# A change to a kernel

A Trainium2 kernel in raw Bass. Each change is traced through the code before it is run; then its result is given, and at the end why.

## The inputs

From the reference program:

~~~python
kernel_name = 'mk_gps_d1_gnn_r32_b9fa19'
~~~

The reference program's inputs, by name, type and shape:

~~~text
x: float32 [3125, 256]
src: int32 [50000]
dst: int32 [50000]
L0_gnn_W: float32 [256, 256]
L0_gnn_att_src: float32 [8, 32]
L0_gnn_att_dst: float32 [8, 32]
L0_gnn_bias: float32 [256]
L0_gnn_W_res: float32 [256, 256]
L0_gnn_ln1_g: float32 [256]
L0_gnn_ln1_b: float32 [256]
L0_gnn_ln2_g: float32 [256]
L0_gnn_ln2_b: float32 [256]
L0_gnn_ffn_w1: float32 [256, 1024]
L0_gnn_ffn_b1: float32 [1024]
L0_gnn_ffn_w2: float32 [1024, 256]
L0_gnn_ffn_b2: float32 [256]
L0_mix_t: float32 [4]
L0_mix_w_qkv: float32 [256, 384]
L0_mix_mem_kv: float32 [2, 4, 32, 4]
L0_mix_w_out: float32 [128, 256]
L0_mix_b_out: float32 [256]
L0_mix_g_out: float32 [256]
L0_mix_g_pre: float32 [256]
L0_ffn_Wr: float32 [256, 8]
L0_ffn_br: float32 [8]
L0_ffn_ln_g: float32 [8, 256]
L0_ffn_ln_b: float32 [8, 256]
L0_ffn_W1: float32 [8, 256, 1024]
L0_ffn_b1: float32 [8, 1024]
L0_ffn_W2: float32 [8, 1024, 256]
L0_ffn_b2: float32 [8, 256]
~~~

## The kernel

This version passes the check below. Parts that the changes do not touch are left out, as marked.

~~~python
from contextlib import ExitStack
import concourse.bass as bass
from concourse import mybir
P = 128
F32 = mybir.dt.float32
BF16 = mybir.dt.bfloat16
I32 = mybir.dt.int32
ALU = mybir.AluOpType
ACT = mybir.ActivationFunctionType
AX_X = mybir.AxisListType.X
RMAX = bass.bass_isa.ReduceOp.max
N = 3125
E = 50000
D = 256
KT = D // P
TILES = -(-N // P)
NP = TILES * P
FULL = N // P
REST = N - FULL * P
GH, GHD = 8, 32
MH, MHD, MEM = 4, 32, 4
MC = MH * MHD
# ... lines 23 to 26 left out
JG = 4
EG = JG * P
GROUPS = -(-E // EG)
GFULL = E // EG
GREST = E - GFULL * EG
ITEMS = GROUPS + TILES - 1
RING = 3
GRING = 4
# ... lines 35 to 40 left out
LAST, OWN, NEXT = range(3)
NEED_BITS, NEED_PER = ITEMS.bit_length(), GRING
NEED = -(-GROUPS // NEED_PER) * NEED_PER
BACK, FIELDS = 2, 4
BLOCK_BITS = (TILES - 1).bit_length()
WORDS = ITEMS + 2
# ... lines 47 to 52 stand in the diff
    def __init__(self, w1h, w1l, w2h, w2l):
        self.w1h, self.w1l, self.w2h, self.w2l = w1h, w1l, w2h, w2l
class Chain:
    def __init__(self, eng, sem, n=0):
        self.eng, self.sem, self.n = eng, sem, n
# ... lines 58 to 61 left out
def by_pairs(eng, lo, hi, body):
    pairs = (hi - lo) // 2
    if pairs:
        with eng.Fori(0, pairs) as m:
            body(m * 2 + lo, lo % 2)
            body(m * 2 + (lo + 1), (lo + 1) % 2)
    if (hi - lo) % 2:
        body(hi - 1, (hi - 1) % 2)
# ... lines 70 to 73 left out
def field(nc, eng, word, at, top):
    return within(nc, eng, (word >> at) & ((1 << top.bit_length()) - 1), top)
# ... lines 76 to 80 left out
def after(eng, sem, n):
    if not (isinstance(n, int) and n <= 0):
        eng.wait_ge(sem, n)
def row_on_all(v):
    return v.rearrange("(a d) -> a d", a=1).to_broadcast([P, v.shape[0]])
def setup_and_nodes(nc, k, a):
    with ExitStack() as own, nc.Block() as block:
        def sb(name, shape, dt=F32):
            return own.enter_context(nc.sbuf_tensor(name, shape, dt))
        def ps(name, shape):
            return own.enter_context(nc.psum_tensor(name, shape, F32))
        def sem(name):
            return own.enter_context(nc.semaphore(name))
# ... lines 94 to 96 left out
        gbias = sb("gbias", [P, D])
        att = sb("att", [P, 2, D])
        g1c = sb("g1c", [P, 3, KT])
# ... lines 100 to 105 stand in the diff
        start_b = sb("start_b", [P, 1])
        cnt_sb = sb("cnt_sb", [P, TILES + 1])
        step_b = sb("step_b", [P, P])
        mask_g = sb("mask_g", [P, 1])
        need_f = sb("need_f", [1, NEED])
        need_i = sb("need_i", [1, NEED], I32)
        weight = sb("weight", [P, FIELDS])
# ... lines 113 to 121 left out
        an = sb("an", [P, 2, D])
# ... lines 123 to 133 left out
        kexp_t = sb("kexp_t", [P, 2, P])
# ... lines 135 to 138 left out
        qmax = sb("qmax", [P, TILES * MH])
        qsum = sb("qsum", [P, TILES * MH])
        ps_a = [ps(f"ps_a{i}", [P, KT, P]) for i in range(2)]
# ... lines 142 to 147 stand in the diff
            sem(n) for n in ("s_edge_f", "s_edge_t", "s_edge_out", "s_below", "s_cnt", "s_steps", "s_items"))
        s_dve, s_scale, s_an, s_bn, s_ta, s_tb, s_at, s_bt, s_hr, s_qkv, s_hr_out, s_qkv_out = (
            sem(n) for n in ("s_dve", "s_scale", "s_an", "s_bn", "s_ta", "s_tb", "s_at", "s_bt", "s_hr", "s_qkv",
                             "s_hr_out", "s_qkv_out"))
        s_nodes, s_gmax, s_gall, s_zself, s_wself, s_kmax, s_kexp, s_kt, s_kt_out, s_ctx = (
            sem(n) for n in ("s_nodes", "s_gmax", "s_gall", "s_zself", "s_wself", "s_kmax", "s_kexp", "s_kt",
                             "s_kt_out", "s_ctx"))
        s_var, s_root = sem("s_var"), sem("s_root")
        s_ctx_n, s_ctx_t, s_ctx_to, s_cw, s_q0, s_q1, s_act = (
# ... lines 157 to 170 stand in the diff
            sp.dma_start(wout[:], a.m_wout).then_inc(s_w, 16)
            for n, v in enumerate((a.ln1_g, a.ln1_b, a.m_gpre)):
                sp.dma_start(g1c[:, n, :], cols(v)).then_inc(s_row, 16)
# ... lines 174 to 179 left out
            sp.dma_start(k.rows_in.rearrange("(t p) d -> p t d", p=P),
                         zero_row[:].unsqueeze(1).to_broadcast([P, MOE_STEPS * WIDE, D])).then_inc(s_zeroed, 16)
            sp.wait_ge(s_edge_f, 1)
            sp.dma_start(k.dst_f, edge_f[0:GROUPS, 1, :]).then_inc(s_dstf, 16)
            sp.wait_ge(s_qkv_out, TILES)
            sp.dma_start(keys[:, N:N + MEM], a.m_mem[0].rearrange("h d m -> (h d) m")).then_inc(s_memkv, 16)
            sp.dma_start(vals[REST:REST + MEM, FULL, 0:MC], a.m_mem[1].rearrange("h d m -> m (h d)")).then_inc(s_memkv, 16)
            sp.wait_ge(s_nodes, 1)
# ... lines 188 to 192 left out
        def _(pool):
            nc.gpsimd.memset(edge_i[:, 0, :], 0).then_inc(s_clear, 1)
            nc.gpsimd.memset(edge_i[:, 1, :], NP + P).then_inc(s_clear, 1)
            nc.gpsimd.memset(k.acc[:, FULL, :], 0.0).then_inc(s_clear, 1)
            nc.gpsimd.iota(k.pidx[:], pattern=[[0, 1]], base=0, channel_multiplier=1,
                           allow_small_or_imprecise_dtypes=True).then_inc(s_iota, 1)
            nc.gpsimd.iota(k.iota_n[:], pattern=[[1, NP]], base=0, channel_multiplier=0,
                           allow_small_or_imprecise_dtypes=True).then_inc(s_iota, 1)
            nc.gpsimd.iota(k.node_id[:], pattern=[[P, TILES]], base=0, channel_multiplier=1,
                           allow_small_or_imprecise_dtypes=True).then_inc(s_iota, 1)
            nc.gpsimd.iota(edge0[:], pattern=[[EG, GROUPS]], base=0, channel_multiplier=0,
                           allow_small_or_imprecise_dtypes=True).then_inc(s_iota, 1)
            nc.gpsimd.iota(mask_g[:], pattern=[[0, 1]], base=0, channel_multiplier=EG,
                           allow_small_or_imprecise_dtypes=True).then_inc(s_iota, 1)
            nc.gpsimd.memset(vals[:, :, MC:MC + 1], 1.0).then_inc(s_iota, 1)
            nc.gpsimd.memset(need_f[:], 0.0).then_inc(s_iota, 1)
            nc.gpsimd.memset(zero_row[:], 0.0).then_inc(s_iota, 1)
            pool.wait_ge(s_gmax, 1)
            nc.gpsimd.partition_all_reduce(gmax[:, 1, :], gmax[:, 0, :], P, RMAX).then_inc(s_gall, 1)
# ... lines 212 to 218 stand in the diff
            link(nc.vector.tensor_tensor(st_b[:], stats[:, :, 2], stats[:, :, 5], ALU.add))
            link(nc.vector.scalar_tensor_tensor(out=st_v[:], in0=st_a[:], scalar=D / 4.0, in1=st_b[:], op0=ALU.mult,
# ... lines 221 to 225 left out
            link(nc.vector.reciprocal(st_a[:], rstd[:]))
# ... lines 227 to 229 left out
            link(nc.vector.reciprocal(rstd[:], st_b[:]))
            link(nc.vector.tensor_scalar(rstd[:], rstd[:], 2.0, None, ALU.mult))
        @block.vector
        def _(dve):
            link = Chain(dve, s_dve)
            link(nc.vector.memset(k.ones[:], 1.0))
            link(nc.vector.memset(head_mask[:], 0.0))
            for h in range(MH):
# ... lines 238 to 279 stand in the diff
                                        ALU.subtract, ALU.mult)
            by_pairs(dve, 0, TILES - 1, norm0)
            link(nc.vector.tensor_scalar(k.xn0[:, TILES - 1, :], k.acc[:, TILES - 1, :], mean[:, TILES - 1:TILES],
# ... lines 283 to 285 left out
            nc.vector.scalar_tensor_tensor(out=rms[:], in0=st_b[:], scalar=float(D), in1=st_v[:], op0=ALU.mult,
                                           op1=ALU.add).then_inc(s_var, 1)
            dve.wait_ge(s_root, 3)
# ... lines 289 to 300 stand in the diff
                    m = nc.vector.tensor_scalar(an_t[:, par, kt, :], ps_a[par][:, kt, :], g1c[:, 0, kt:kt + 1],
                                                g1c[:, 1, kt:kt + 1], ALU.mult, ALU.add)
# ... lines 303 to 332 stand in the diff
            link(nc.vector.scalar_tensor_tensor(out=k.node_am[:, :, GH:2 * GH], in0=zself[:], scalar=SLOPE,
                                                in1=zself[:], op0=ALU.mult, op1=ALU.max))
# ... lines 335 to 339 left out
            link(nc.vector.tensor_reduce(kmax[:, 0:1], keys[:, 0:N + MEM], AX_X, ALU.max))
            nc.vector.tensor_scalar(kmax[:, 1:2], kmax[:, 0:1], -1.0, None, ALU.mult).then_inc(s_kmax, 1)
            qv = k.q[:].rearrange("p t (h d) -> p (t h) d", h=MH)
# ... lines 343 to 355 stand in the diff
                hv = k.agg[:, t0:t1, 0:D].rearrange("p t (h d) -> p t h d", h=GH)
# ... lines 357 to 362 stand in the diff
                                           op0=ALU.mult, op1=ALU.mult).then_inc(s_ctx_n, 1)
            dve.wait_ge(s_ctx_t, 1)
# ... lines 365 to 374 stand in the diff
                act.wait_ge(s_var, n + 1)
                nc.scalar.activation(v[:], v[:], ACT.Sqrt).then_inc(s_root, 1)
            act.wait_ge(s_scale, 1)
            act.wait_ge(s_row, 16 * 11)
# ... lines 379 to 385 stand in the diff
                    m = nc.scalar.activation(bn_t[:, par, kt, :], ps_b[par][:, kt, :], ACT.Copy, scale=g1c[:, 2, kt:kt + 1])
# ... lines 387 to 439 stand in the diff
            def turn(i, par):
                pe.wait_ge(s_an, i + 1)
                after(pe, s_at, i - 1)
                for kt in range(KT):
                    m = nc.tensor.transpose(ps_a[par][:, kt, :], an[:, par, kt * P:(kt + 1) * P], k.ident[:])
                m.then_inc(s_ta, 1)
                pe.wait_ge(s_bn, i + 1)
                after(pe, s_bt, i - 1)
                for kt in range(KT):
                    m = nc.tensor.transpose(ps_b[par][:, kt, :], bn[:, par, kt * P:(kt + 1) * P], k.ident[:])
                m.then_inc(s_tb, 1)
            def products(i, par):
                pe.wait_ge(s_at, i + 1)
                after(pe, s_hr_out, i - 1)
                for kt in range(KT):
                    m = nc.tensor.matmul(ps_hr[par][:], an_t[:, par, kt, :], w_hr[:, kt, :], start=(kt == 0),
                                         stop=(kt == KT - 1))
                m.then_inc(s_hr, 1)
                pe.wait_ge(s_bt, i + 1)
                after(pe, s_qkv_out, i - 1)
# ... lines 460 to 469 left out
            def node(i, par):
                turn(i + 1, 1 - par)
                products(i, par)
            turn(0, 0)
            node(0, 0)
# ... lines 475 to 480 stand in the diff
            def key_turn(i, par):
                pe.wait_ge(s_kexp, i + 1)
                after(pe, s_kt_out, i - 1)
                nc.tensor.transpose(ps_a[par][:, 0, :], kexp[:, par, :], k.ident[:]).then_inc(s_kt, 1)
            def context(i, par, first=False, last=False):
                pe.wait_ge(s_kt_out, i + 1)
                nc.tensor.matmul(ps_hr[0][:, 0:MC + 1], kexp_t[:, par, :], vals[:, i, :], start=first,
                                 stop=last).then_inc(s_ctx, 1)
# ... lines 489 to 491 left out
            def both(i, par):
                key_turn(i + 1, 1 - par)
                context(i, par)
            by_pairs(pe, 1, TILES - 1, both)
            context(TILES - 1, (TILES - 1) % 2, last=True)
            pe.wait_ge(s_ctx_n, 1)
            nc.tensor.transpose(ps_a[0][:, 0, :], ctx_n[:], k.ident[:]).then_inc(s_ctx_t, 1)
            pe.wait_ge(s_ctx_to, 1)
            nc.tensor.matmul(ps_hr[1][:, 0:D], ctx_t[:], wout[:], start=True, stop=True).then_inc(s_cw, 1)
def graph_items(nc, k, a):
    with ExitStack() as own, nc.Block() as block:
        def sb(name, shape, dt=F32):
            return own.enter_context(nc.sbuf_tensor(name, shape, dt))
        def sem(name):
            return own.enter_context(nc.semaphore(name))
        rows = sb("rows", [P, GRING, JG, ROW])
        index = sb("index", [P, GRING, JG], I32)
        dst_all = sb("dst_all", [P, GRING, EG])
        sel = sb("sel", [P, RING, JG, P])
        sel_t = sb("sel_t", [P, RING, EG])
        wx = sb("wx", [P, RING, JG, ROW])
        z = sb("z", [P, RING, 4, JG, GH])
        ps_am = [own.enter_context(nc.psum_tensor(f"ps_am{i}", [P, JG, 2 * GH], F32)) for i in range(RING)]
        ps_sum = [own.enter_context(nc.psum_tensor(f"ps_sum{i}", [P, ROW], F32)) for i in range(RING)]
        s_row = [sem(f"s_row{i}") for i in range(GRING)]
        s_dst = [sem(f"s_dst{i}") for i in range(GRING)]
# ... lines 518 to 521 left out
        def groups(eng, name, issue, landed):
            def turn(m, slots):
                for slot in range(slots):
                    n = slot % NEED_PER
                    if n == 0:
                        word = eng.value_load(k.need[0:1, bass.ds(m * (GRING // NEED_PER) + slot // NEED_PER, 1)], min_val=0,
                                              max_val=(1 << NEED_BITS * NEED_PER) - 1)
                    eng.wait_ge(s_wx, (word >> (NEED_BITS * n)) & ((1 << NEED_BITS) - 1))
                    eng.sem_inc(s_turn[name], 1)
                    issue(m * GRING + slot, slot)
                    landed((slot - 1) % GRING, m - (slot == 0))
            for slot in range(GRING):
# ... lines 534 to 536 left out
            with eng.Fori(0, GROUPS // GRING - 1) as m:
                turn(m + 1, GRING)
            turn(GROUPS // GRING, GROUPS % GRING)
            landed((GROUPS - 1) % GRING, (GROUPS - 1) // GRING)
        @block.gpsimd
        def _(pool):
            def gather(g, slot):
                nc.gpsimd.tensor_copy(index[:, slot, :], k.src_i[:, :, g]).then_inc(s_index, 1)
                pool.wait_ge(s_index, g + 1)
                pool.sem_inc(s_turn["index"], 1)
                for j in range(JG):
                    nc.gpsimd.indirect_dma_start(rows[:, slot, j, :], None, k.table, bass.IndirectOffsetOnAxis(
# ... lines 549 to 551 left out
        def _(sp):
            def spread(g, slot):
                sp.dma_start(dst_all[:, slot, :], k.dst_f[bass.ds(g, 1), :].to_broadcast([P, EG])).then_inc(s_dst[slot], 16)
            def landed(slot, turn):
                sp.wait_ge(s_dst[slot], (turn + 1) * 16)
                sp.sem_inc(s_dst_in, 1)
                sp.wait_ge(s_row[slot], (turn + 1) * (16 * JG))
                sp.sem_inc(s_rows_in, 1)
            groups(sp, "sp", spread, landed)
        def blocks(eng, i, lo):
            words, found = {}, {}
            def block(n):
                at = (n - lo) // FIELDS
                if at not in words:
                    words[at] = eng.value_load(k.items[0:1, bass.ds(i + (lo + at * FIELDS + BACK + 1), 1)], min_val=0,
                                               max_val=(1 << BLOCK_BITS * FIELDS) - 1)
                if n not in found:
                    found[n] = field(nc, eng, words[at], BLOCK_BITS * ((n - lo) % FIELDS), TILES - 1)
                return found[n]
            return block
        def group(eng, i, b):
            return within(nc, eng, (i - b) & ((1 << GROUPS.bit_length()) - 1), GROUPS - 1)
        @block.vector
        def _(dve):
            def select_t(i, s, g, slot, b):
                dve.wait_ge(s_dst_in, g + 1)
                after(dve, s_am, i - 2)
                nc.vector.tensor_scalar(sel_t[:, s, :], dst_all[:, slot, :], k.node_id[:, bass.ds(b, 1)], None,
                                        ALU.is_equal).then_inc(s_sel_t, 1)
            def weigh(i, s, slot):
                dve.wait_ge(s_w, i + 1)
                nc.vector.tensor_tensor(
                    wx[:, s, :, 0:D].rearrange("p j (h d) -> p j h d", h=GH),
                    rows[:, slot, :, 0:D].rearrange("p j (h d) -> p j h d", h=GH),
                    wx[:, s, :, D:ROW].unsqueeze(3).to_broadcast([P, JG, GH, GHD]), ALU.mult).then_inc(s_wx, 1)
            def add(i, s, b):
                dve.wait_ge(s_sum, i + 1)
                after(dve, s_add, i)
                nc.vector.tensor_tensor(k.agg[:, b, :], k.agg[:, b, :], ps_sum[s][:], ALU.add).then_inc(s_add, 1)
            def step(i, s, b, back=BACK, ahead=True):
# ... lines 592 to 595 left out
                nc.vector.tensor_tensor(zz[:, 0], rows[:, g & (GRING - 1), :, D:ROW], ps_am[s][:, :, 0:GH],
# ... lines 597 to 604 left out
                if back:
                    weigh(i - 1, (s - 1) % RING, group(dve, i - 1, b(-1)) & (GRING - 1))
                if back == BACK:
                    add(i - 2, (s - 2) % RING, b(-2))
                if ahead:
                    g = group(dve, i + 2, b(2))
                    select_t(i + 2, (s + 2) % RING, g, g & (GRING - 1), b(2))
# ... lines 612 to 618 left out
            select_t(1, 1, g, g & (GRING - 1), b(1))
# ... lines 620 to 624 left out
            for n in range(BACK):
                step(end + n, n, lambda at: b(n + at), ahead=False)
            weigh(end + 1, 1, group(dve, end + 1, b(1)) & (GRING - 1))
# ... lines 628 to 630 left out
        def _(act):
            def select(i, s, g, b):
                after(act, s_sum, i - 2)
                for j in range(JG):
                    m = nc.scalar.activation(sel[:, s, j, :], k.iota_n[:, bass.ds(b * P, P)], ACT.Abs, scale=-1.0,
                                             bias=k.dst_e[:, j, bass.ds(g, 1)])
                m.then_inc(s_abs, 1)
                act.wait_ge(s_abs, i + 1)
                nc.scalar.activation(sel[:, s], sel[:, s], ACT.Relu, scale=-1.0, bias=k.ones[:, 0:1]).then_inc(s_sel, 1)
            def weights(i, s):
                act.wait_ge(s_z, i + 1)
                nc.scalar.activation(wx[:, s, :, D:ROW], z[:, s, 3], ACT.Exp).then_inc(s_w, 1)
# ... lines 643 to 658 left out
        def _(pe):
            def shares(i, s, b):
                pe.wait_ge(s_sel_t, i + 1)
                after(pe, s_z, i - 2)
                for j in range(JG):
# ... lines 664 to 666 left out
            def sums(i, s):
                pe.wait_ge(s_wx, i + 1)
                pe.wait_ge(s_sel, i + 1)
                after(pe, s_add, i - 2)
                for j in range(JG):
                    m = nc.tensor.matmul(ps_sum[s][:], sel[:, s, j, :], wx[:, s, j, :], start=(j == 0), stop=(j == JG - 1))
# ... lines 673 to 689 left out
def feed_forward(nc, sb, ps, sem, n, width, name, gelu, weights, b1, xin, s_xin, gain, words=None):
# ... lines 691 to 700 left out
    s_turned, s_gained, s_xhi, s_x, s_up, s_gelu, s_hhi, s_h = (
        sem(name + v) for v in ("_turned", "_gained", "_xhi", "_x", "_up", "_gelu", "_hhi", "_h"))
    f.s_down, f.s_y, f.s_turned = sem(name + "_down"), sem(name + "_y"), s_turned
    def word(eng, i):
        return None if words is None else words(eng, i)
    def turn(pe, i, par):
        pe.wait_ge(s_xin, i + 1)
        after(pe, s_x, i)
        for kt in range(KT):
            for w in range(width):
                m = nc.tensor.transpose(ps_x[:, kt, w * P:(w + 1) * P], xin[:, par, w, kt * P:(kt + 1) * P], f.ident)
        m.then_inc(s_turned, 1)
    def up(pe, i, par, w):
        pe.wait_ge(s_x, i + 1)
        for q in range(2):
            after(pe, s_gelu, i * 2 + (q - 1))
# ... lines 717 to 723 left out
    def down(pe, i, par, w):
        after(pe, f.s_y, i - 1)
# ... lines 726 to 748 left out
    def act_program(act):
        def step(i, par):
            bias = b1(act, word(act, i))
            for q in range(2):
# ... lines 753 to 760 left out
                nc.scalar.copy(hh[:, par, q * half:(q + 1) * half], hf[:, q]).then_inc(s_hhi, 1)
# ... lines 762 to 764 left out
    def split_x(dve, i, par, w, which=NEXT):
# ... lines 766 to 777 left out
        nc.vector.tensor_tensor(xl[:, par], from_[:], xh[:, par], ALU.subtract).then_inc(s_x, 1)
# ... lines 779 to 784 left out
        def step(i, par, ahead=True):
# ... lines 786 to 808 left out
def row_sums(nc, dve, link, t, src):
    if src is not None:
        def one(i, _):
# ... lines 812 to 817 left out
    link(nc.vector.scalar_tensor_tensor(out=t.sq[:], in0=t.a[:], scalar=D / 4.0, in1=t.b[:], op0=ALU.mult, op1=ALU.add))
# ... lines 819 to 841 left out
def nodes_finish(nc, k, a):
    with ExitStack() as own, nc.Block() as block:
        def sb(name, shape, dt=F32):
            return own.enter_context(nc.sbuf_tensor(name, shape, dt))
        def ps(name, shape):
            return own.enter_context(nc.psum_tensor(name, shape, F32))
        def sem(name):
            return own.enter_context(nc.semaphore(name))
# ... lines 850 to 864 left out
        f.ident = k.ident[:]
# ... lines 866 to 873 left out
        def _(pool):
            nc.gpsimd.tensor_tensor(k.acc[:], k.acc[:], k.xn0[:], ALU.add).then_inc(s_base, 1)
# ... lines 876 to 879 left out
        def _(pe):
            def turn(i, par):
                pe.wait_ge(s_qcopy, i + 1)
                after(pe, s_qt_out, i - 1)
                nc.tensor.transpose(f.ps_y[par][:, 0, 0:P], qs[:, par, 0, 0:P], k.ident[:]).then_inc(s_qt, 1)
            def mix(i, par):
# ... lines 886 to 889 left out
                nc.tensor.matmul(out, k.ones[0:1, :], k.bout[0:1, :], start=False, stop=True).then_inc(s_mix, 1)
# ... lines 891 to 902 left out
        def _(act):
            def step(i, par):
                after(act, s_qt, i - 1)
                nc.scalar.copy(qs[:, par, 0, 0:P], k.q[:, i, :]).then_inc(s_qcopy, 1)
            def out(i, par):
                act.wait_ge(s_qt, i + 1)
                after(act, s_mix, i - 1)
                nc.scalar.copy(qt[:, par, :], f.ps_y[par][:, 0, 0:P]).then_inc(s_qt_out, 1)
            def mixed(i, par):
# ... lines 912 to 915 left out
                nc.scalar.activation(squares[:, par, :], rows, ACT.Square, accum_out=norm[:, bass.ds(i, 1)]).then_inc(s_mix_out, 1)
# ... lines 917 to 930 left out
            nc.scalar.copy(w.w1h[:], raw1[:].rearrange("p k (m b) -> p k b m", b=HB)).then_inc(s_whi, 1)
            nc.scalar.copy(w.w2h[:], raw2[:]).then_inc(s_whi, 1)
# ... lines 933 to 940 left out
        def _(dve):
# ... lines 942 to 965 left out
            base = link.n
            def before(i, par):
# ... lines 968 to 975 left out
                nc.vector.tensor_tensor(k.acc[:, i, :], k.acc[:, i, :], xin[:, par, 0, :], ALU.add).then_inc(s_acc, 1)
            def leave(i, par, *_):
                dve.wait_ge(f.s_down, i + 1)
                dve.wait_ge(s_acc, i + 1)
                nc.vector.tensor_tensor(k.acc[:, i, :], k.acc[:, i, :], f.ps_y[par][:, 0, :], ALU.add).then_inc(f.s_y, 1)
            f.dve(dve, before, leave)
def route(nc, k, a):
    with ExitStack() as own, nc.Block() as block:
        def sb(name, shape, dt=F32):
            return own.enter_context(nc.sbuf_tensor(name, shape, dt))
        def ps(name, shape):
            return own.enter_context(nc.psum_tensor(name, shape, F32))
        def sem(name):
            return own.enter_context(nc.semaphore(name))
# ... lines 990 to 999 left out
        logit, eq, enc, o1, o2, both, rank, total, incl = (
# ... lines 1001 to 1025 left out
        def _(sp):
            sp.dma_start(wr[:], a.e_Wr.rearrange("(k p) e -> p k e", p=P)).then_inc(s_small, 16)
            sp.dma_start(br[:], row_on_all(a.e_br)).then_inc(s_small, 16)
            def load(e, par):
                after(sp, s_lo1, e - 1)
                sp.dma_start(raw1[par][:], a.e_W1[bass.ds(e, 1), :, :].rearrange("e (k p) h -> p (e k) h", p=P)).then_inc(
                    s_raw1[par], 16)
                after(sp, s_lo2, e)
                sp.dma_start(raw2[0][:], a.e_W2[bass.ds(e, 1), :, :].rearrange("e (p b) d -> p (e b) d", b=HB)).then_inc(
# ... lines 1035 to 1063 left out
        def _(act):
            roots(nc, act, t, 1, 1)
            def out(i, par):
                act.wait_ge(s_turned, i + 1)
                after(act, s_logit, i - 1)
                nc.scalar.copy(xt_t[:, par], ps_t[par][:]).then_inc(s_xt_t, 1)
# ... lines 1070 to 1074 left out
            nc.scalar.activation(best[:, 2, :], best[:, 2, :], ACT.Exp).then_inc(s_exp, 1)
            def high(e, par):
                act.wait_ge(s_raw1[par], e * 8 + (16 - 8 * par))
                nc.scalar.copy(k.w1[:, e, 0], raw1[par][:].rearrange("p k (m b) -> p k b m", b=HB)).then_inc(s_hi1, 1)
                act.wait_ge(s_raw2, (e + 1) * 16)
                nc.scalar.copy(k.w2[:, e, 0], raw2[0][:]).then_inc(s_hi2, 1)
            by_pairs(act, 0, EXP, high)
        @block.tensor
        def _(pe):
# ... lines 1084 to 1106 left out
            nc.tensor.matmul(ps_n[:], k.ones[:], both[:], start=True, stop=True).then_inc(s_rank, 1)
        @block.vector
        def _(dve):
# ... lines 1110 to 1141 left out
            nc.vector.tensor_tensor(both[:], o1[:], o2[:], ALU.add).then_inc(s_both, 1)
# ... lines 1143 to 1181 left out
            base = link.n
            PER_EXPERT = TILES // EXP
            assert PER_EXPERT >= 2
            def counted(i, par):
# ... lines 1186 to 1205 left out
def experts(nc, k, a):
    with ExitStack() as own, nc.Block() as block:
        def sb(name, shape, dt=F32):
            return own.enter_context(nc.sbuf_tensor(name, shape, dt))
        def ps(name, shape):
            return own.enter_context(nc.psum_tensor(name, shape, F32))
        def sem(name):
            return own.enter_context(nc.semaphore(name))
# ... lines 1214 to 1221 left out
        def word(eng, i):
# ... lines 1223 to 1225 left out
        def weights(pe, w):
            both = (expert(pe, w, which) for which in (OWN, LAST))
# ... lines 1228 to 1233 left out
        f.ident = k.ident[:]
        @block.gpsimd
        def _(pool):
# ... lines 1237 to 1239 left out
            def load(i, par):
                after(pool, f.s_turned, i - 1)
                pool.sem_inc(s_pool, 1)
                pool.dma_start(xin[:, par], k.rows_in[bass.ds(i * MP, MP), :].rearrange("(p w) d -> p w d", w=WIDE)).then_inc(s_load[par], 16)
# ... lines 1244 to 1250 left out
        def _(sp):
# ... lines 1252 to 1257 left out
            def store(i, par):
                sp.wait_ge(f.s_y, i + 1)
                sp.dma_start(k.rows_out[bass.ds(i * MP, MP), :].rearrange("(p w) d -> p w d", w=WIDE), y[:, par]).then_inc(s_store[par], 16)
# ... lines 1261 to 1280 left out
def combine(nc, k, a):
    with ExitStack() as own, nc.Block() as block:
        def sb(name, shape, dt=F32):
            return own.enter_context(nc.sbuf_tensor(name, shape, dt))
        def sem(name):
            return own.enter_context(nc.semaphore(name))
# ... lines 1287 to 1312 left out
        def _(dve):
            def total(i, par):
                dve.wait_ge(s_got, i + 1)
                nc.vector.scalar_tensor_tensor(out=k.acc[:, i, :], in0=got[:, par, 0, :], scalar=k.share[:, i, 0:1],
                                               in1=k.acc[:, i, :], op0=ALU.mult, op1=ALU.add).then_inc(s_first, 1)
                dve.wait_ge(s_first, i + 1)
                nc.vector.scalar_tensor_tensor(out=k.acc[:, i, :], in0=got[:, par, 1, :], scalar=k.share[:, i, 1:2],
                                               in1=k.acc[:, i, :], op0=ALU.mult, op1=ALU.add).then_inc(s_sum, 1)
            by_pairs(dve, 0, TILES, total)
        @block.sync
        def _(sp):
            def store(i, par):
                sp.wait_ge(s_sum, i + 1)
                sp.dma_start(a.out[bass.ds(i * P, P), :], k.acc[:, i, :]).then_inc(s_out, 16)
            by_pairs(sp, 0, FULL, store)
            sp.wait_ge(s_sum, TILES)
            sp.dma_start(a.out[FULL * P:N, :], k.acc[0:REST, FULL, :]).then_inc(s_out, 16)
# ... lines 1330 to 1375 left out
        k.ident = keep(top, "ident", [P, P])
        k.ones = keep(top, "ones", [P, P])
        k.pidx = keep(top, "pidx", [P, 1])
        k.acc = keep(top, "acc", [P, TILES, D])
# ... lines 1380 to 1431 left out
~~~

## The check

Each version is built for the chip and then run in the instruction-level simulator with its race detector on. The run must end, and the outputs must be finite and agree with the reference within bounds. A version can fail by a data race, a semaphore race, a deadlock, NaN or inf, wrong values, a read of memory that it has not written, or a refusal by the build. The simulator fills memory that was never written with NaN and refuses most reads of bytes that still belong to an earlier tile.

## Change 1, to the kernel above

~~~diff
--- before.py
+++ after.py
@@ -47,6 +47,7 @@
 EPS = 1e-5
 SLOPE = 0.2
 BIG = 1e30
+HALF = FULL // 4 * 2
 class Names:
     pass
 class Weights:
@@ -100,6 +101,7 @@
         edge_i = sb("edge_i", [P, 2, EG], I32)
         edge_f = sb("edge_f", [P, 2, EG])
         below = sb("below", [P, TILES])
+        edge_less = sb("edge_less", [P, EG])
         edge0 = sb("edge0", [P, GROUPS])
         small = sb("small", [P, P])
         start_g = sb("start_g", [P, 1])
@@ -142,6 +144,7 @@
         ps_b = [ps(f"ps_b{i}", [P, KT, P]) for i in range(2)]
         ps_hr = [ps(f"ps_hr{i}", [P, 2 * D]) for i in range(2)]
         ps_qkv = [ps(f"ps_qkv{i}", [P, 3 * MC]) for i in range(2)]
+        s_x2 = sem("s_x2")
         s_x, s_w, s_row, s_edge, s_tab = (sem(n) for n in ("s_x", "s_w", "s_row", "s_edge", "s_tab"))
         s_clear, s_iota, s_dstf, s_memkv = (sem(n) for n in ("s_clear", "s_iota", "s_dstf", "s_memkv"))
         s_edge_f, s_edge_t, s_edge_out, s_below, s_cnt, s_steps, s_items = (
@@ -157,14 +160,15 @@
             sem(n) for n in ("s_ctx_n", "s_ctx_t", "s_ctx_to", "s_cw", "s_q0", "s_q1", "s_act"))
         @block.sync
         def _(sp):
+            sp.dma_start(k.acc[:, 0:HALF, :], a.x[0:HALF * P, :].rearrange("(t p) d -> p t d", p=P)).then_inc(s_x, 16)
             sp.wait_ge(s_clear, 2)
             for n, v in enumerate((a.src, a.dst)):
                 sp.dma_start(edge_i[0:GFULL, n, :], v[0:GFULL * EG].rearrange("(g e) -> g e", e=EG)).then_inc(s_edge, 16)
                 sp.dma_start(edge_i[GFULL:GROUPS, n, 0:GREST],
                              v[GFULL * EG:E].rearrange("(g e) -> g e", g=1)).then_inc(s_edge, 16)
             sp.wait_ge(s_clear, 3)
-            sp.dma_start(k.acc[:, 0:FULL, :], a.x[0:FULL * P, :].rearrange("(t p) d -> p t d", p=P)).then_inc(s_x, 16)
-            sp.dma_start(k.acc[0:REST, FULL, :], a.x[FULL * P:N, :]).then_inc(s_x, 16)
+            sp.dma_start(k.acc[:, HALF:FULL, :], a.x[HALF * P:FULL * P, :].rearrange("(t p) d -> p t d", p=P)).then_inc(s_x2, 16)
+            sp.dma_start(k.acc[0:REST, FULL, :], a.x[FULL * P:N, :]).then_inc(s_x2, 16)
             sp.dma_start(w_hr[:, :, 0:D], a.g_W.rearrange("(k p) n -> p k n", p=P)).then_inc(s_w, 16)
             sp.dma_start(w_hr[:, :, D:2 * D], a.g_Wres.rearrange("(k p) n -> p k n", p=P)).then_inc(s_w, 16)
             sp.dma_start(w_qkv[:], a.m_qkv.rearrange("(k p) n -> p k n", p=P)).then_inc(s_w, 16)
@@ -212,7 +216,10 @@
         def layer_stats(dve, link, src, n):
             def one(t, _):
                 nc.vector.bn_stats(stats[:, t, :], src[:, t, :])
-            by_pairs(dve, 0, TILES - 1, one)
+            by_pairs(dve, 0, HALF, one)
+            if n == 1:
+                dve.wait_ge(s_x2, 32)
+            by_pairs(dve, HALF, TILES - 1, one)
             link(nc.vector.bn_stats(stats[:, TILES - 1, :], src[:, TILES - 1, :]))
             link(nc.vector.tensor_tensor(st_a[:], stats[:, :, 1], stats[:, :, 4], ALU.subtract))
             link(nc.vector.tensor_tensor(st_a[:], st_a[:], st_a[:], ALU.mult))
@@ -238,42 +245,7 @@
                 link(nc.vector.memset(head_mask[MHD * h:MHD * h + MHD, MHD * h:MHD * h + MHD], float(MHD) ** -0.5))
             dve.wait_ge(s_iota, 8)
             link(nc.vector.tensor_scalar(k.ident[:], k.iota_n[:, 0:P], k.pidx[:, 0:1], None, ALU.is_equal))
-            dve.wait_ge(s_edge, 64)
-            nc.vector.tensor_copy(edge_f[:], edge_i[:]).then_inc(s_edge_f, 1)
-            dve.wait_ge(s_edge_f, 1)
-            for b in range(TILES):
-                link(nc.vector.tensor_scalar(an[0:GROUPS, :, :].rearrange("p a b -> p (a b)"), edge_f[0:GROUPS, 1, :],
-                                             float(P * b), 0.0, ALU.is_lt, ALU.add,
-                                             accum_out=below[0:GROUPS, b:b + 1]))
-            nc.vector.tensor_copy(small[0:1, 0:1], below[0:1, 0:1]).then_inc(s_below, 1)
-            dve.wait_ge(s_edge_t, 1)
-            nc.vector.tensor_copy(k.src_i[:], ps_hr[0][:, 0:JG * GROUPS].rearrange("p (j g) -> p j g", j=JG)).then_inc(s_edge_out, 1)
-            nc.vector.tensor_copy(k.dst_e[:], ps_hr[1][:, 0:JG * GROUPS].rearrange("p (j g) -> p j g", j=JG)).then_inc(s_edge_out, 1)
-            dve.wait_ge(s_cnt, 1)
-            link(nc.vector.tensor_copy(cnt_sb[:, 0:TILES], ps_a[0][:, 0, 0:TILES]))
-            link(nc.vector.tensor_copy(cnt_sb[0:TILES, TILES:TILES + 1], ps_a[0][0:TILES, 1, 0:1]))
-            link(nc.vector.tensor_scalar(small[:, 0:TILES - 1], cnt_sb[:, 1:TILES], mask_g[:, 0:1], 0.0, ALU.is_le,
-                                         ALU.add, accum_out=start_g[:]))
-            link(nc.vector.tensor_tensor(start_g[:], start_g[:], k.pidx[:], ALU.add))
-            link(nc.vector.tensor_scalar(small[0:TILES, 0:GROUPS - 1], edge0[0:TILES, 1:GROUPS],
-                                         cnt_sb[0:TILES, TILES:TILES + 1], 0.0, ALU.is_lt, ALU.add,
-                                         accum_out=start_b[0:TILES, :]))
-            link(nc.vector.tensor_tensor(start_b[0:TILES, :], start_b[0:TILES, :], k.pidx[0:TILES, :], ALU.add))
-            link(nc.vector.tensor_scalar(step_b[0:TILES, :], k.iota_n[0:TILES, 0:P], start_b[0:TILES, 0:1], None, ALU.is_ge))
-            link(nc.vector.tensor_scalar(weight[:, 0:1], k.pidx[:], 1.0, None, ALU.is_ge))
-            for n in range(1, FIELDS):
-                m = nc.vector.tensor_scalar(weight[:, n:n + 1], k.pidx[:], 1.0, float(1 << n * BLOCK_BITS), ALU.is_ge, ALU.mult)
-            m.then_inc(s_steps, 1)
-            dve.wait_ge(s_items, 1)
-            link(nc.vector.tensor_copy(k.items[:], ps_a[1][0:1, 0, 0:WORDS]))
-            link(nc.vector.tensor_copy(need_f[0:1, GRING:GROUPS], ps_b[1][0:1, 0, 0:GROUPS - GRING]))
-            ni = need_i[0:1, :].rearrange("p (m s) -> p m s", s=NEED_PER)
-            link(nc.vector.tensor_copy(need_i[:], need_f[:]))
-            for n in range(1, NEED_PER):
-                link(nc.vector.tensor_scalar(ni[:, :, n], ni[:, :, n], n * NEED_BITS, None, ALU.logical_shift_left))
-                link(nc.vector.tensor_tensor(ni[:, :, 0], ni[:, :, 0], ni[:, :, n], ALU.bitwise_or))
-            link(nc.vector.tensor_copy(k.need[:], ni[:, :, 0]))
-            dve.wait_ge(s_x, 32)
+            dve.wait_ge(s_x, 16)
             layer_stats(dve, link, k.acc, 1)
             def norm0(t, _):
                 nc.vector.tensor_scalar(k.xn0[:, t, :], k.acc[:, t, :], mean[:, bass.ds(t, 1)], rstd[:, bass.ds(t, 1)],
@@ -289,12 +261,18 @@
             link(nc.vector.tensor_scalar(rms[:], rms[:], 1e-12, None, ALU.max))
             link(nc.vector.reciprocal(rms[:], rms[:]))
             nc.vector.tensor_scalar(rms[:], rms[:], float(D) ** 0.5, None, ALU.mult).then_inc(s_scale, 1)
+            dve.wait_ge(s_edge, 64)
+            nc.vector.tensor_copy(edge_f[:], edge_i[:]).then_inc(s_edge_f, 1)
+            dve.wait_ge(s_edge_f, 1)
+            dve.wait_ge(s_edge_t, 1)
+            nc.vector.tensor_copy(k.src_i[:], ps_hr[0][:, 0:JG * GROUPS].rearrange("p (j g) -> p j g", j=JG)).then_inc(s_edge_out, 1)
+            nc.vector.tensor_copy(k.dst_e[:], ps_hr[1][:, 0:JG * GROUPS].rearrange("p (j g) -> p j g", j=JG)).then_inc(s_edge_out, 1)
             dve.wait_ge(s_row, 16 * 11)
             def an_of(i, par):
                 after(dve, s_ta, i - 1)
                 nc.vector.tensor_scalar(an[:, par, :], k.xn0[:, i, :], mean[:, bass.ds(i, 1)], rstd[:, bass.ds(i, 1)],
                                         ALU.subtract, ALU.mult).then_inc(s_an, 1)
-            def node(i, par, ahead=True):
+            def gained(i, par, ahead=True):
                 dve.wait_ge(s_ta, i + 1)
                 after(dve, s_hr, i - 1)
                 for kt in range(KT):
@@ -303,30 +281,55 @@
                 m.then_inc(s_at, 1)
                 if ahead:
                     an_of(i + 2, par)
+            def node(i, par):
                 dve.wait_ge(s_hr, i + 1)
                 nc.vector.tensor_tensor(k.res[:, i, :], ps_hr[par][:, D:2 * D], gbias[:], ALU.add)
                 link(nc.vector.tensor_copy(k.agg[:, i, 0:D], ps_hr[par][:, 0:D]))
-                nc.vector.tensor_copy(small[:, 0:1], small[:, 1:2]).then_inc(s_hr_out, 1)
+                nc.vector.tensor_copy(small[:, 0:1], k.ones[:, 0:1]).then_inc(s_hr_out, 1)
                 nc.vector.tensor_tensor(prod[:, 0, :], k.agg[:, i, 0:D], att[:, 0, :], ALU.mult)
                 link(nc.vector.tensor_tensor(prod[:, 1, :], k.agg[:, i, 0:D], att[:, 1, :], ALU.mult))
                 nc.vector.tensor_reduce(k.agg[:, i, D:ROW], prod[:, 0, :].rearrange("p (h d) -> p h d", h=GH), AX_X, ALU.add)
                 link(nc.vector.tensor_reduce(k.node_am[:, i, 0:GH], prod[:, 1, :].rearrange("p (h d) -> p h d", h=GH),
                                              AX_X, ALU.add))
+                link(nc.vector.tensor_scalar(edge_less[0:GROUPS, :], edge_f[0:GROUPS, 1, :], k.iota_n[0:GROUPS, bass.ds(i * P, 1)],
+                                             0.0, ALU.is_lt, ALU.add, accum_out=below[0:GROUPS, bass.ds(i, 1)]))
+            def both(i, par):
+                gained(i + 1, 1 - par)
+                node(i, par)
             an_of(0, 0)
             an_of(1, 1)
-            node(0, 0)
-            node(1, 1)
-            base, per = link.n, 3
+            gained(0, 0)
+            both(0, 0)
+            both(1, 1)
+            base, per = link.n, 4
             def counted(i, par):
                 link.n = (i - 2) * per + base
-                node(i, par)
-            by_pairs(dve, 2, TILES - 2, counted)
-            link.n = base + per * (TILES - 4)
-            node(TILES - 2, (TILES - 2) % 2, False)
-            node(TILES - 1, (TILES - 1) % 2, False)
-            nc.vector.tensor_copy(small[:, 0:1], small[:, 1:2]).then_inc(s_nodes, 1)
+                both(i, par)
+            by_pairs(dve, 2, TILES - 3, counted)
+            link.n = base + per * (TILES - 5)
+            for i in range(TILES - 3, TILES):
+                if i + 1 < TILES:
+                    gained(i + 1, (i + 1) % 2, False)
+                node(i, i % 2)
+            nc.vector.tensor_copy(small[:, P - 2:P - 1], k.ones[:, 0:1]).then_inc(s_nodes, 1)
+            nc.vector.tensor_copy(small[:, P - 1:P], k.ones[:, 0:1]).then_inc(s_below, 1)
             nc.vector.tensor_reduce(gmax[:, 0, :], k.agg[:, :, D:ROW].rearrange("p t h -> p h t"), AX_X,
                                     ALU.max).then_inc(s_gmax, 1)
+            dve.wait_ge(s_cnt, 1)
+            link(nc.vector.tensor_copy(cnt_sb[:, 0:TILES], ps_b[0][:, 0, 0:TILES]))
+            link(nc.vector.tensor_copy(cnt_sb[0:TILES, TILES:TILES + 1], ps_b[0][0:TILES, 1, 0:1]))
+            link(nc.vector.tensor_scalar(small[:, 0:TILES - 1], cnt_sb[:, 1:TILES], mask_g[:, 0:1], 0.0, ALU.is_le,
+                                         ALU.add, accum_out=start_g[:]))
+            link(nc.vector.tensor_tensor(start_g[:], start_g[:], k.pidx[:], ALU.add))
+            link(nc.vector.tensor_scalar(small[0:TILES, 0:GROUPS - 1], edge0[0:TILES, 1:GROUPS],
+                                         cnt_sb[0:TILES, TILES:TILES + 1], 0.0, ALU.is_lt, ALU.add,
+                                         accum_out=start_b[0:TILES, :]))
+            link(nc.vector.tensor_tensor(start_b[0:TILES, :], start_b[0:TILES, :], k.pidx[0:TILES, :], ALU.add))
+            link(nc.vector.tensor_scalar(step_b[0:TILES, :], k.iota_n[0:TILES, 0:P], start_b[0:TILES, 0:1], None, ALU.is_ge))
+            link(nc.vector.tensor_scalar(weight[:, 0:1], k.pidx[:], 1.0, None, ALU.is_ge))
+            for n in range(1, FIELDS):
+                m = nc.vector.tensor_scalar(weight[:, n:n + 1], k.pidx[:], 1.0, float(1 << n * BLOCK_BITS), ALU.is_ge, ALU.mult)
+            m.then_inc(s_steps, 1)
             dve.wait_ge(s_gall, 1)
             link(nc.vector.tensor_tensor(zself[:], k.node_am[:, :, 0:GH],
                                          gmax[:, 1:2, :].to_broadcast([P, TILES, GH]), ALU.add))
@@ -343,13 +346,15 @@
             link(nc.vector.tensor_reduce(qmax[:], qv, AX_X, ALU.max))
             nc.vector.tensor_tensor(qv, qv, qmax[:].unsqueeze(2).to_broadcast([P, TILES * MH, MHD]),
                                     ALU.subtract).then_inc(s_q0, 1)
-            def key_tile(i, par):
-                dve.wait_ge(s_kt, i + 1)
-                after(dve, s_ctx, i - 1)
-                nc.vector.tensor_copy(kexp_t[:, par, :], ps_a[par][:, 0, :]).then_inc(s_kt_out, 1)
-            key_tile(0, 0)
-            key_tile(1, 1)
-            by_pairs(dve, 2, TILES, key_tile)
+            dve.wait_ge(s_items, 1)
+            link(nc.vector.tensor_copy(k.items[:], ps_b[1][0:1, 0, 0:WORDS]))
+            link(nc.vector.tensor_copy(need_f[0:1, GRING:GROUPS], ps_b[1][0:1, 1, 0:GROUPS - GRING]))
+            ni = need_i[0:1, :].rearrange("p (m s) -> p m s", s=NEED_PER)
+            link(nc.vector.tensor_copy(need_i[:], need_f[:]))
+            for n in range(1, NEED_PER):
+                link(nc.vector.tensor_scalar(ni[:, :, n], ni[:, :, n], n * NEED_BITS, None, ALU.logical_shift_left))
+                link(nc.vector.tensor_tensor(ni[:, :, 0], ni[:, :, 0], ni[:, :, n], ALU.bitwise_or))
+            link(nc.vector.tensor_copy(k.need[:], ni[:, :, 0]))
             dve.wait_ge(s_tab, 16)
             dve.wait_ge(s_wself, 1)
             for t0, t1 in ((0, 13), (13, TILES)):
@@ -357,6 +362,10 @@
                 link(nc.vector.tensor_tensor(hv, hv, zself2[:, t0:t1, :].unsqueeze(3).to_broadcast([P, t1 - t0, GH, GHD]),
                                              ALU.mult))
             link(nc.vector.tensor_copy(k.agg[:, :, D:ROW], zself2[:]))
+            dve.wait_ge(s_q1, 1)
+            link(nc.vector.tensor_reduce(qsum[:], qv, AX_X, ALU.add))
+            link(nc.vector.reciprocal(qsum[:], qsum[:]))
+            link(nc.vector.tensor_tensor(qv, qv, qsum[:].unsqueeze(2).to_broadcast([P, TILES * MH, MHD]), ALU.mult))
             dve.wait_ge(s_ctx, TILES)
             link(nc.vector.reciprocal(rz[:], ps_hr[0][:, MC:MC + 1]))
             nc.vector.scalar_tensor_tensor(out=ctx_n[:], in0=ps_hr[0][:, 0:MC], scalar=rz[:, 0:1], in1=head_mask[:],
@@ -365,10 +374,6 @@
             nc.vector.tensor_copy(ctx_t[:], ps_a[0][:, 0, :]).then_inc(s_ctx_to, 1)
             dve.wait_ge(s_cw, 1)
             link(nc.vector.tensor_copy(k.cw[:], ps_hr[1][:, 0:D]))
-            dve.wait_ge(s_q1, 1)
-            link(nc.vector.tensor_reduce(qsum[:], qv, AX_X, ALU.add))
-            link(nc.vector.reciprocal(qsum[:], qsum[:]))
-            link(nc.vector.tensor_tensor(qv, qv, qsum[:].unsqueeze(2).to_broadcast([P, TILES * MH, MHD]), ALU.mult))
         @block.scalar
         def _(act):
             for n, v in enumerate((rstd, rstd, rms)):
@@ -379,7 +384,7 @@
             def bn_of(i, par):
                 after(act, s_tb, i - 1)
                 nc.scalar.activation(bn[:, par, :], k.xn0[:, i, :], ACT.Copy, scale=rms[:, bass.ds(i, 1)]).then_inc(s_bn, 1)
-            def node(i, par, ahead=True):
+            def gained(i, par, ahead=True):
                 act.wait_ge(s_tb, i + 1)
                 after(act, s_qkv, i - 1)
                 for kt in range(KT):
@@ -387,53 +392,59 @@
                 m.then_inc(s_bt, 1)
                 if ahead:
                     bn_of(i + 2, par)
+            def node(i, par):
                 act.wait_ge(s_qkv, i + 1)
                 nc.scalar.copy(k.q[:, i, :], ps_qkv[par][:, 0:MC])
                 nc.scalar.copy(vals[:, i, 0:MC], ps_qkv[par][:, MC:2 * MC])
                 nc.scalar.copy(keys[:, bass.ds(i * P, P)], ps_qkv[par][:, 2 * MC:3 * MC]).then_inc(s_qkv_out, 1)
+            def both(i, par):
+                gained(i + 1, 1 - par)
+                node(i, par)
             bn_of(0, 0)
             bn_of(1, 1)
-            node(0, 0)
-            node(1, 1)
-            by_pairs(act, 2, TILES - 2, node)
-            node(TILES - 2, (TILES - 2) % 2, False)
-            node(TILES - 1, (TILES - 1) % 2, False)
+            gained(0, 0)
+            both(0, 0)
+            both(1, 1)
+            by_pairs(act, 2, TILES - 3, both)
+            for i in range(TILES - 3, TILES):
+                if i + 1 < TILES:
+                    gained(i + 1, (i + 1) % 2, False)
+                node(i, i % 2)
             act.wait_ge(s_zself, 1)
             nc.scalar.activation(zself2[:], zself[:], ACT.Exp).then_inc(s_wself, 1)
             act.wait_ge(s_kmax, 1)
             def key_exp(i, par):
                 after(act, s_kt, i - 1)
                 nc.scalar.activation(kexp[:, par, :], keys[:, bass.ds(i * P, P)], ACT.Exp, bias=kmax[:, 1:2]).then_inc(s_kexp, 1)
+            def key_out(i, par):
+                act.wait_ge(s_kt, i + 1)
+                after(act, s_ctx, i - 1)
+                nc.scalar.copy(kexp_t[:, par, :], ps_a[par][:, 0, :]).then_inc(s_kt_out, 1)
+            def key_tile(i, par):
+                key_exp(i + 1, 1 - par)
+                key_out(i, par)
             key_exp(0, 0)
-            key_exp(1, 1)
-            by_pairs(act, 2, TILES - 1, key_exp)
+            key_tile(0, 0)
+            key_tile(1, 1)
+            by_pairs(act, 2, HALF, key_tile)
+            act.wait_ge(s_q0, 1)
+            qf = k.q[:].rearrange("p t c -> p (t c)")
+            nc.scalar.activation(qf, qf, ACT.Exp).then_inc(s_q1, 1)
+            by_pairs(act, HALF, TILES - 2, key_tile)
             par = (TILES - 1) % 2
             act.wait_ge(s_kt, TILES - 2)
             nc.scalar.activation(kexp[:, par, 0:REST + MEM], keys[:, N - REST:N + MEM], ACT.Exp, bias=kmax[:, 1:2])
             nc.scalar.activation(kexp[:, par, REST + MEM:P], k.ones[:, REST + MEM:P], ACT.Copy, scale=0.0).then_inc(s_kexp, 1)
-            act.wait_ge(s_q0, 1)
-            qf = k.q[:].rearrange("p t c -> p (t c)")
-            nc.scalar.activation(qf, qf, ACT.Exp).then_inc(s_q1, 1)
+            key_out(TILES - 2, TILES % 2)
+            key_out(TILES - 1, par)
         @block.tensor
         def _(pe):
             pe.wait_ge(s_edge_f, 1)
-            pe.wait_ge(s_below, 1)
             for n in range(2):
                 for j in range(JG):
                     m = nc.tensor.transpose(ps_hr[n][:, j * GROUPS:(j + 1) * GROUPS],
                                             edge_f[0:GROUPS, n, j * P:(j + 1) * P], k.ident[0:GROUPS, 0:GROUPS])
             m.then_inc(s_edge_t, 1)
-            nc.tensor.matmul(ps_a[0][:, 0, 0:TILES], k.ones[0:GROUPS, :], below[0:GROUPS, :], start=True, stop=True)
-            nc.tensor.matmul(ps_a[0][0:TILES, 1, 0:1], below[0:GROUPS, :], k.ones[0:GROUPS, 0:1], start=True,
-                             stop=True).then_inc(s_cnt, 1)
-            pe.wait_ge(s_steps, 1)
-            word = ps_a[1][0:1, 0, :]
-            for n in reversed(range(FIELDS)):
-                gap = FIELDS - 1 - n
-                nc.tensor.matmul(word[:, gap:WORDS], weight[0:TILES, n:n + 1], step_b[0:TILES, 0:WORDS - gap],
-                                 start=(gap == 0), stop=(n == 0))
-            nc.tensor.matmul(ps_b[1][0:1, 0, 0:GROUPS - GRING], start_g[:, 0:1], k.ident[:, 1:1 + GROUPS - GRING],
-                             start=True, stop=True).then_inc(s_items, 1)
             pe.wait_ge(s_edge_out, 2)
             pe.wait_ge(s_scale, 1)
             pe.wait_ge(s_w, 64)
@@ -475,6 +486,19 @@
             node(1, 1)
             by_pairs(pe, 2, TILES - 1, node)
             products(TILES - 1, (TILES - 1) % 2)
+            pe.wait_ge(s_below, 1)
+            pe.wait_ge(s_bt, TILES)
+            nc.tensor.matmul(ps_b[0][:, 0, 0:TILES], k.ones[0:GROUPS, :], below[0:GROUPS, :], start=True, stop=True)
+            nc.tensor.matmul(ps_b[0][0:TILES, 1, 0:1], below[0:GROUPS, :], k.ones[0:GROUPS, 0:1], start=True,
+                             stop=True).then_inc(s_cnt, 1)
+            pe.wait_ge(s_steps, 1)
+            word = ps_b[1][0:1, 0, :]
+            for n in reversed(range(FIELDS)):
+                gap = FIELDS - 1 - n
+                nc.tensor.matmul(word[:, gap:WORDS], weight[0:TILES, n:n + 1], step_b[0:TILES, 0:WORDS - gap],
+                                 start=(gap == 0), stop=(n == 0))
+            nc.tensor.matmul(ps_b[1][0:1, 1, 0:GROUPS - GRING], start_g[:, 0:1], k.ident[:, 1:1 + GROUPS - GRING],
+                             start=True, stop=True).then_inc(s_items, 1)
             pe.wait_ge(s_hr_out, TILES)
             pe.wait_ge(s_at, TILES)
             pe.wait_ge(s_memkv, 32)
~~~

### Trace

1. Hunks in order.
 - `HALF = FULL // 4 * 2`: FULL is 24, so 12.
 - `edge_less` [P, 512] fp32 is added, 2 KiB per partition. `s_x2` is added.
 - SP: acc tiles 0..11 load first on `s_x`. Tiles 12..23 and the rest load after `s_clear` 3 on `s_x2`.
 - `layer_stats`: loop split at 12, with a wait on `s_x2`.
 - DVE: the edge, count, step and item work leaves the front. Edge conversion goes behind `s_scale`, the `below` counts into the node loop, counts and steps behind `s_gmax`, items behind `s_q0`.
 - DVE and ACT node loops split into `gained` and `node`; `per` goes from 3 to 4.
 - Markers read `k.ones` instead of `small[:, 1:2]`.
 - `key_tile` moves from DVE to ACT; the q exp sits between two key loops; the q normalisation moves earlier.
 - PE: count and item matmuls move behind the node loop, into ps_b[0] and ps_b[1].

2. Input load. Does the first DMA meet a memset? Pool clears `k.acc[:, FULL, :]`, tile 24; the DMA writes tiles 0..11. Disjoint. The tile-24 DMA still stands behind `sp.wait_ge(s_clear, 3)`. DVE waits `s_x` 16 (one DMA in all), reads tiles 0..11, then `s_x2` 32 (two DMAs, full total) before tiles 12..24. by_pairs(0,12) and by_pairs(12,24) are both even, and the linked bn_stats takes 24. `n == 1` is the call on `k.acc`; a later call on xn0 needs no load. Both counts are full totals, so no partial DMA count can satisfy them.

3. Edge conversion. `edge_f` is made after `s_edge` 64 (four DMAs). PE starts with `pe.wait_ge(s_edge_f, 1)` and transposes with k.ident, which DVE wrote under a link before that increment. DVE then waits `s_edge_t` and copies both ps_hr banks, and PE waits `s_edge_out` 2 before products. Could SP block this? Its edge and x DMAs come before its own `s_edge_f` wait, and that increment needs nothing behind it. No cycle. Lines 174 to 179 are left out.

4. Marker sources. With the counts moved, `small[:, 1:2]` would be unwritten during the nodes. The new line reads `k.ones[:, 0:1]`, memset as the first linked DVE instruction, so that trap is avoided. The final markers use columns 126 and 127; later uses reach columns 0..23 and 0..96, so no overlap. Column 0 from the last node is followed by a linked op before its rewrite.

5. Counting inside the node. For tile i the scalar is `k.iota_n[0:GROUPS, bass.ds(i * P, 1)]`, value 128·i, the same as float(P*b). The iota is covered by `s_iota` 8: five iotas and three memsets. Input and output are 98 partitions by 512, both starting at partition 0, fp32. The pointer scalar and the 0.0 immediate are a legal mix. All 25 columns of `below` are written by i = 0..24. `edge_less` is rewritten once per node, with a linked instruction each time.

6. Chain count. `node` links: agg copy, prod[1], node_am reduce, below count: four; `gained` none. `per` = 4 agrees. Base is taken after nodes 0 and 1. The loop runs i = 2..21, twenty trips, so link.n = base + 4·20, and TILES - 5 is 20. Closed. Remaining nodes are 22, 23, 24.

7. Tiles ahead. gained(0) issues an_of(2), both(0) → gained(1) → an_of(3), both(21) → gained(22) → an_of(24). gained(23) and gained(24) pass False. Each of 25 is made once. ACT has the same shape, so bn is complete too.

8. Does the new order deadlock against PE? PE: turn0, turn1, products0, turn2, products1, turn3, products2. DVE: gained0 (s_ta 1), gained1 (s_ta 2), node0 (s_hr 1), gained2 (s_ta 3, s_hr 1), node1 (s_hr 2), gained3 (s_ta 4). turn1 needs s_an 2 and s_at 0: met. turn2 needs s_an 3 from gained0 and s_at 1. products1 needs s_at 2. products2 needs s_at 3 and s_hr_out 1, from node0. turn3 needs s_an 4, from gained1. In the middle, gained(i+1) needs turn(i+1), which stands ahead of products(i) and needs from DVE an_of(i+1) and s_at i, both given in gained(i-1). Last: gained(24) needs turn(24), which wants s_an 25 from gained(22) and s_at 23 from gained(22). No cycle. ACT satisfies s_bt and s_qkv_out likewise.

9. Buffer reuse in that order: gained(i+1) rewrites an_t[1-par] behind s_hr ≥ i, which is products(i-1), the last reader. ACT uses s_qkv in the same way.

10. Moved matmuls in ps_b. ACT's last readers of ps_b are gained(23) and gained(24); PE waits `s_bt` TILES = 25. The counts go to ps_b[0] with two complete start groups. Then `s_steps` is waited, which DVE gives after reading ps_b[0] and writing weight, step_b and start_g. In ps_b[1], the word group has start at gap 0 over 124 columns (WORDS = 122 + 2); the three others accumulate on columns inside it. The start_g matmul into half 1 comes after that group has ended, so its start clears bits nobody needs. DVE reads cnt from ps_b[0] and items and need from ps_b[1][.,0] and [.,1]: the names agree with the writes. DVE reads ps_b[1] while PE may work in ps_a and ps_hr. Are those other banks? The sizes (four 1 KiB, two 2 KiB, two 1.5 KiB) packed tight would have the last tensor cross a bank; eight tensors in eight banks fits, and a conflict there needs a shared bank the printed lines do not show.

11. Waits around it: s_below comes before s_gmax, PE gives s_cnt, DVE gives s_steps, then waits s_gall from Pool. s_items is waited after s_q0. PE then waits s_hr_out 25, s_at 25 and s_memkv 32, none of which depends on DVE past that point. The SP table DMA waits `s_nodes`, incremented after the last linked node op; agg is rewritten only after `s_tab`.

12. Key loop on ACT. key_exp 0; exp1, out0; exp2, out1; loop 2..11; q exp; loop 12..22 (five pairs, then tile 22 with par 0); manual exp24 in par 0 after s_kt 23; out23 with par 25 % 2 = 1; out24 with par 0. key_out(2) needs s_kt 3 (key_turn(2): s_kexp 3 and s_kt_out 1 met) and s_ctx 1 (context 0). kexp_t[par] is rewritten after context(i-2), and ps_a[par] is rewritten by PE after s_kt_out i-1. Lines 489 to 491 are left out, but both(1) must be preceded by turns 0 and 1 and context 0. Last: context(24) needs s_kt_out 25, met.

13. Could the q exp at 12 block? s_q0 comes from DVE after s_gall and kmax, before any s_ctx wait. DVE's s_q1 wait now precedes `s_ctx` TILES; ACT's exp needs s_q0 and twelve key tiles, and PE does not wait on DVE there. PE's ctx_n transpose into ps_a[0] follows context(24), hence ACT's last read.

14. Space: growth is 2 KiB; the full total cannot be formed from the printed lines, with the large tensors coming to somewhat under 200 KiB.

15. Weighing: no fault was found. The riskiest new access is the count and item matmuls in ps_b, closed by `pe.wait_ge(s_bt, TILES)`, with the uninitialised `small` column closed by the change to `k.ones`. Remaining doubt lies in SBUF space and left-out lines. The forecast is a pass.

Verdict before the run: it passes the check (chance of passing: 87 in 100).

### Result

The version passed the check.

## Why change 1 passed

A near version failed with a data race:

~~~text
RaceCondition: Single-core race (core 0)
WRITE(small) without proper synchronization with prior op WRITE(small) which is DVE instruction #392, but this WRITE is only synchronized with DVE instructions through #391.
Prior Instruction I-651 : DVE TensorCopy wait:S[s_dve]>=137 out=[dt.float32@small_set:[[128, 128], [1, 1]]] in=[dt.float32@ones_set:[[128, 128], [1, 1]]]  update:S[s_nodes]++1
Current Instruction I-652 : DVE TensorCopy out=[dt.float32@small_set:[[128, 128], [1, 1]]] in=[dt.float32@ones_set:[[128, 128], [1, 1]]]  update:S[s_below]++1
~~~

From that version to this one:

~~~diff
--- before.py
+++ after.py
@@ -312,6 +312,6 @@
                     gained(i + 1, (i + 1) % 2, False)
                 node(i, i % 2)
-            nc.vector.tensor_copy(small[:, 0:1], k.ones[:, 0:1]).then_inc(s_nodes, 1)
-            nc.vector.tensor_copy(small[:, 0:1], k.ones[:, 0:1]).then_inc(s_below, 1)
+            nc.vector.tensor_copy(small[:, P - 2:P - 1], k.ones[:, 0:1]).then_inc(s_nodes, 1)
+            nc.vector.tensor_copy(small[:, P - 1:P], k.ones[:, 0:1]).then_inc(s_below, 1)
             nc.vector.tensor_reduce(gmax[:, 0, :], k.agg[:, :, D:ROW].rearrange("p t h -> p h t"), AX_X,
                                     ALU.max).then_inc(s_gmax, 1)
~~~

The easiest place to break is the pair of DVE markers after the node loop. They are two consecutive `tensor_copy` instructions with no wait between them, each incrementing its own semaphore.

In the near version both wrote `small[:, 0:1]`. The message names I-651, which updates `s_nodes`, and I-652, which updates `s_below`. Both have the same `small` output. The second write is synchronized only through DVE instruction #391, while the first is #392. The rule, from the message, is that two writes of the same bytes need an ordering the checker can see, and program order on DVE did not count as one.

The passing lines write `small[:, P - 2:P - 1]` and `small[:, P - 1:P]`, columns 126 and 127, so the two share no bytes. The later writes of `small` reach columns 0..23 and 0..96, so they miss both markers. The copy inside `node` writes column 0, but linked instructions follow it before column 0 is written again. All three markers read `k.ones`, written by a linked memset, so no unwritten byte of `small` is read.

The moved count matmuls reuse `ps_b` only after `pe.wait_ge(s_bt, TILES)`, behind ACT's last reads. The `s_bt` guard was not run with anything removed.

On a chip. No chip run of this version is shown, and a pass in the simulator leaves that open.

The trace in hindsight. The forecast was right. Step 4 decides the marker place: it puts the markers in columns 126 and 127 and finds later uses at 0..23 and 0..96. It never compares the two markers with each other, though that is the pair the near version lost on; its column numbers imply the answer. Step 10 left open whether bank placement makes a conflict, and step 14 left the space total unformed, with "somewhat under 200 KiB" a guess; the pass shows the version fits in SBUF at the build and that bank placement made nothing this check reports. Step 12 leans on the PE lines left out before `both`, and step 3 on left-out SP lines.

To carry over. When blocks are moved so that two signalling copies on DVE become adjacent without a wait, compare their output bytes with each other as well as with later uses of the scratch tensor.
